# A change to a kernel

A Trainium2 kernel in Tile for eight cores. Each change is traced through the code before it is run; then its result is given, and at the end why.

## The inputs

From the reference program:

~~~python
kernel_name = 'mk_xattn_ffn_d2_seqx_r4_faa24a'
~~~

The reference program's inputs, by name, type and shape, before any split over the cores:

~~~text
x: bfloat16 [4, 512, 512]
ctx_512: bfloat16 [4, 512, 128]
L0_xattn_W_k: bfloat16 [128, 128]
L0_xattn_b_k: bfloat16 [128]
L0_xattn_ln_gamma: bfloat16 [512]
L0_xattn_ln_beta: bfloat16 [512]
L0_ffn_router_w: bfloat16 [16, 512]
L0_ffn_e_bias: bfloat16 [16]
L0_ffn_gate_up_proj: bfloat16 [16, 384, 512]
L0_ffn_down_proj: bfloat16 [16, 512, 192]
L0_ffn_shared_gate_w: bfloat16 [192, 512]
L0_ffn_shared_up_w: bfloat16 [192, 512]
L0_ffn_shared_down_w: bfloat16 [512, 192]
L1_xattn_Wq: bfloat16 [512, 512]
L1_xattn_Wkv_expand: bfloat16 [1024, 128]
L1_xattn_Wout: bfloat16 [512, 512]
L1_ffn_W1: bfloat16 [2048, 512]
L1_ffn_W2: bfloat16 [512, 2048]
~~~

## The kernel

This version passes the check below.

~~~python
import concourse.bass as bass
from concourse import mybir
F32 = mybir.dt.float32
BF = mybir.dt.bfloat16
I16 = mybir.dt.int16
ALU = mybir.AluOpType
ACTF = mybir.ActivationFunctionType
AX = mybir.AxisListType
ENG = mybir.EngineType
P = 128
NG = 8
ON_ACT = set()
NS = 4
F, L = 1, 0
ORDER = """
kv pr hF hF kv hL pr hF hL hL hF nb hL pr pr pr hF pr hL pr pr hF sdm rt g1 pr g0 pr d1 pr hF g2 hF d0 F8 F8
hF F8 F8 hF hL F0 F0 F0 g3 F1 F1 F1 F2 F0 d3 F2 F1 d2 F2 F0 d4 g4 g5 F1 F2 F3 F3 d5 F3 hL hL F2 hL L8 F3 hL mk
L8 L8 g6 F3 L0 L0 L0 L0 L1 L1 L1 L8 L1 F4 F4 F4 F5 F5 L0 F5 d7 F6 L2 L2 F6 F6 F4 F5 g7 L1 F4 L2 F5 F7 F7 F6 d6
L2 F7 F6 L3 L3 F7 L3 F7 L4 L4 L3 L2 L4 L5 eF L5 L5 aF L4 aF L3 L6 L6 L5 L6 L7 L6 L4 L7 L7 aF aF L5 L7 aF aF w2
L6 aF L7 eL pr aF aF aF w2 w2 aF aF aF aF aF aF aF aF aF aF aF aL pr aF aF aF aF aF aF pr aL aF aF aF aF aF aF
aF aL vF aF aF aF aL vF aF aF aF aF aF aL aL aF aF vF vF aF vF aF aL aL aL aL aL aL aL aL vF aL aL aL aL aL aL
aL aL vF aL aL aL vF aL aL aL aL vF vF aL aL aL aL aL aF aL aL aL aL aL aL aF vL fF aL vL fF aL vL vL fF fF vL
vL fF aL fF fF aL fF fF fL fL w2 nF fF fF nF fL fL nF fF nF fF sF fL fL fL fL fL fL fL fL nL nL nL nL fL nL nL
nL nL fL sL
"""
def input_shard_spec():
    return {
        "x": (("core_a", "core_b"), None, None),
        "ctx_512": (("core_a", "core_b"), None, None),
    }
def kernel(tc, ins, outs):
    nc = tc.nc
    out = outs[0][:, :, :]
    x_d = ins["x"][:, :, :]
    ctx_d = ins["ctx_512"][:, :, :]
    pid = nc.partition_id()
    par = pid % 2
    from contextlib import ExitStack
    with ExitStack() as st:
        W = st.enter_context(tc.sbuf_pool(name="w", bufs=1))
        WB = st.enter_context(tc.sbuf_pool(name="wb", bufs=1))
        S = st.enter_context(tc.sbuf_pool(name="s", bufs=2))
        R3 = st.enter_context(tc.sbuf_pool(name="r3", bufs=3))
        PS = st.enter_context(tc.psum_pool(name="ps", bufs=5))
        PA = st.enter_context(tc.psum_pool(name="pa", bufs=3))
        st.enter_context(tc.manual_schedule())
        def mm_ps(shape, dt=F32):
            return PS.tile(shape, dt, name="mm", tag="mm")
        def dmaT(dst, src):
            return nc.sync.dma_start_transpose(out=dst, in_=src)
        nat2 = WB.tile([P, 3072], BF, name="nat2", tag="guT", bufs=NG)
        ctxn = nat2[:, 0:512].rearrange("p (t k) -> p t k", k=P)
        Wkn = nat2[:, 512:640]
        sdn = nat2[:, 640:1408].rearrange("p (t k) -> p t k", k=192)
        rn = nat2[0:16, 1408:1920]
        g_row = nat2[:, 1920:2432]
        b_row = nat2[:, 2432:2944]
        nc.sync.dma_start(out=ctxn, in_=ctx_d[0].rearrange("(t p) k -> p t k", p=P))
        nc.sync.dma_start(out=Wkn, in_=ins["L0_xattn_W_k"][:, :])
        nat = WB.tile([P, 3, 1024], BF, name="nat", tag="guT", bufs=NG)
        sgn = nat[0:96, 1, :].rearrange("p (t k) -> p t k", k=512)
        nc.sync.dma_start(out=sgn, in_=ins["L0_ffn_shared_gate_w"][:, :].rearrange("(t p) k -> p t k", p=96))
        sun = nat[0:96, 2, :].rearrange("p (t k) -> p t k", k=512)
        nc.sync.dma_start(out=sun, in_=ins["L0_ffn_shared_up_w"][:, :].rearrange("(t p) k -> p t k", p=96))
        nc.sync.dma_start(out=sdn, in_=ins["L0_ffn_shared_down_w"][:, :].rearrange("(p t) k -> p t k", p=P))
        nc.sync.dma_start(out=rn, in_=ins["L0_ffn_router_w"][:, :])
        x_bf = W.tile([P, 2, 512], BF, name="x_bf")
        xv = x_d.rearrange("b (s i h) d -> i (b h) s d", s=2, h=2)
        for s in (F, L):
            nc.scalar.dma_start(out=x_bf[:, s, :], in_=xv[:, bass.ds(par, 1), s, :].rearrange("i o d -> i (o d)"))
        Wkvn = nat[:, 0, :].rearrange("p (t k) -> p t k", k=P)
        nc.scalar.dma_start(out=Wkvn, in_=ins["L1_xattn_Wkv_expand"][:, :].rearrange("(p t) k -> p t k", p=P))
        warm = W.tile([P, 1], F32, name="warm")
        nc.vector.memset(warm[:], 0.0)
        warm2 = W.tile([P, 1], F32, name="warm2")
        nc.scalar.activation(out=warm2[:], in_=warm[:], func=ACTF.Exp)
        ident = W.tile([P, P], BF, name="ident")
        nc.gpsimd.memset(ident[:], 1.0)
        nc.gpsimd.affine_select(out=ident[:], in_=ident[:], compare_op=ALU.is_equal, fill=0.0, base=0,
                                pattern=[[-1, P]], channel_multiplier=1)
        nc.gpsimd.dma_start(out=g_row, in_=ins["L0_xattn_ln_gamma"][:].unsqueeze(0).to_broadcast([P, 512]))
        nc.gpsimd.dma_start(out=b_row, in_=ins["L0_xattn_ln_beta"][:].unsqueeze(0).to_broadcast([P, 512]))
        eb_bf = W.tile([P, 16], BF, name="eb_bf")
        nc.gpsimd.dma_start(out=eb_bf[:], in_=ins["L0_ffn_e_bias"][:].unsqueeze(0).to_broadcast([P, 16]))
        gu_d = ins["L0_ffn_gate_up_proj"][:, :, :]
        dn_d = ins["L0_ffn_down_proj"][:, :, :].rearrange("e h i -> (e h) i")
        guT, dT, dR = [], [], []
        for p in range(8):
            g = WB.tile([P, 4, 768], BF, name="guT", tag="guT", bufs=NG)
            dmaT(g[:], gu_d[2 * p : 2 * p + 2].rearrange("e r k -> (e r) k"))
            guT.append(g)
            if p % 2 == 0:
                rows = dn_d[1024 * p : 1024 * p + 2048]
                dd = WB.tile([P, 2, 2048], BF, name="dT", tag="dT", bufs=4)
                dmaT(dd[:, 0:1, :], rows[:, 0:128])
                dmaT(dd[:, 1:2, :], rows[:, 64:192])
                for k in range(2):
                    dT.append(dd[:, 0, 1024 * k : 1024 * k + 1024])
                    dR.append(dd[:, 1, 1024 * k : 1024 * k + 1024])
        WqT = W.tile([P, 4, 512], BF, name="WqT")
        dmaT(WqT[:], ins["L1_xattn_Wq"][:, :])
        WoT = W.tile([P, 4, 512], BF, name="WoT")
        dmaT(WoT[:], ins["L1_xattn_Wout"][:, :])
        W1T = W.tile([P, 4, 2048], BF, name="W1T")
        for k in range(4):
            dmaT(W1T[:, :, 512 * k : 512 * k + 512], ins["L1_ffn_W1"][512 * k : 512 * k + 512, :])
        W2P = []
        def load_w2(k):
            t = WB.tile([P, 6, 512], BF, name="W2p", tag="guT", bufs=NG)
            dmaT(t[:, 0:4, :], ins["L1_ffn_W2"][:, 512 * k : 512 * k + 512])
            W2P.append(t)
        mhalf = W.tile([P, 1], F32, name="mhalf")
        nc.gpsimd.memset(mhalf[:], -0.5)
        one = W.tile([P, 1], BF, name="one")
        nc.gpsimd.memset(one[:], 1.0)
        wm = W.tile([P, 260], F32, name="wm")
        nc.gpsimd.memset(wm[:], 0.0)
        nc.gpsimd.affine_select(out=wm[:], in_=wm[:], compare_op=ALU.is_ge, fill=1e30, base=1,
                                pattern=[[-1, 260]], channel_multiplier=2)
        mask = W.tile([P, 512], F32, name="mask")
        nc.gpsimd.memset(mask[:, 0:256], 0.0)
        V = W.tile([P, 4, 16, 33], BF, name="V")
        nc.vector.memset(V[:], 1.0)
        def rpow(dst, src):
            nc.gpsimd.tensor_tensor(out=dst, in0=src, in1=mhalf[:], op=ALU.pow)
        def ln_stats(src, nm, mul):
            bs = S.tile([P, 6], F32, name="bs", tag=nm + "bs")
            nc.vector.bn_stats(out=bs[:], in_=src)
            mv = S.tile([P, 2], F32, name="mv", tag=nm + "mv")
            nc.vector.bn_aggr(out=mv[:], in_=bs[:])
            ve = S.tile([P, 1], F32, name="ve", tag=nm + "ve")
            c = 1.0 / (mul * mul)
            nc.vector.tensor_scalar(out=ve[:], in0=mv[:, 1:2], scalar1=c, scalar2=1e-5 * c, op0=ALU.mult, op1=ALU.add)
            rs = S.tile([P, 1], F32, name="rs", tag=nm + "rs")
            rpow(rs[:], ve[:])
            return mv, rs
        def norm(dst, src, mv, rs, nm):
            if nm in ON_ACT:
                nb = S.tile([P, 1], F32, name="nb")
                nc.vector.scalar_tensor_tensor(out=nb[:], in0=mv[:, 0:1], scalar=-1.0, in1=rs[:], op0=ALU.mult, op1=ALU.mult)
                nc.scalar.activation(out=dst, in_=src, func=ACTF.Identity, bias=nb[:], scale=rs[:])
            else:
                nc.vector.tensor_scalar(out=dst, in0=src, scalar1=mv[:, 0:1], scalar2=rs[:], op0=ALU.subtract, op1=ALU.mult)
        def ev(nm):
            return nc.scalar.copy if nm in ON_ACT else nc.vector.tensor_copy
        def transp_mm(src):
            tp = mm_ps([P, 4, P], BF)
            for c in range(4):
                nc.tensor.transpose(tp[:, c, :], src[:, c * P : (c + 1) * P], ident[:])
            return tp
        def transp_ev(tp, nm, eng):
            dst = S.tile([P, 4, P], BF, name="xT", tag="l2xT" if nm == "l2" else "xT")
            eng(out=dst[:], in_=tp[:])
            return dst
        def transp(src, nm, eng=None):
            tp = transp_mm(src)
            dst = S.tile([P, 4, P], BF, name="xT", tag="l2xT" if nm == "l2" else "xT")
            (eng or nc.vector.tensor_copy)(out=dst[:], in_=tp[:])
            return dst
        cwT = W.tile([P, 5, P], BF, name="cwT")
        ctxT = cwT[:, 0:4, :].rearrange("p t j -> p (t j)")
        WkT = cwT[:, 4, :]
        kvc = W.tile([P, 4, P], BF, name="kvc")
        kvcT = W.tile([P, 512], BF, name="kvcT")
        eb_row = W.tile([P, 16], F32, name="eb_row")
        rT = W.tile([P, 4, 16], BF, name="rT")
        def g_kv():
            tp = mm_ps([P, 5, P], BF)
            for t in range(4):
                nc.tensor.transpose(tp[:, t, :], ctxn[:, t, :], ident[:])
            nc.tensor.transpose(tp[:, 4, :], Wkn, ident[:])
            ms = mm_ps([P, 1])
            for t in range(4):
                nc.tensor.matmul(ms[:], lhsT=ctxn[:, t, :], rhs=one[:], start=(t == 0), stop=(t == 3))
            nc.vector.tensor_copy(out=cwT[:], in_=tp[:])
            mn = W.tile([P, 1], F32, name="mn")
            nc.vector.tensor_scalar(out=mn[:], in0=ms[:], scalar1=-1.0 / 512, scalar2=None, op0=ALU.mult)
            mhi = W.tile([P, 1], BF, name="mhi")
            nc.vector.tensor_copy(out=mhi[:], in_=mn[:])
            mlo = W.tile([P, 1], BF, name="mlo")
            nc.vector.tensor_tensor(out=mlo[:], in0=mn[:], in1=mhi[:], op=ALU.subtract)
            yield
            kvp = mm_ps([P, 4, P])
            for t in range(4):
                nc.tensor.matmul(kvp[:, t, :], lhsT=cwT[:, t, :], rhs=WkT, start=True, stop=False)
                nc.tensor.matmul(kvp[:, t, :], lhsT=mhi[:].to_broadcast([P, P]), rhs=WkT, start=False, stop=False)
                nc.tensor.matmul(kvp[:, t, :], lhsT=mlo[:].to_broadcast([P, P]), rhs=WkT, start=False, stop=True)
            nc.scalar.copy(out=kvc[:], in_=kvp[:])
            mk = mm_ps([P, 1])
            nc.tensor.matmul(mk[:], lhsT=WkT, rhs=mhi[:], start=True, stop=False)
            nc.tensor.matmul(mk[:], lhsT=WkT, rhs=mlo[:], start=False, stop=True)
            kvtp = mm_ps([P, 512])
            nc.tensor.matmul(kvtp[:], lhsT=WkT, rhs=ctxT, start=True, stop=True)
            mks = W.tile([P, 1], F32, name="mks")
            nc.vector.tensor_copy(out=mks[:], in_=mk[:])
            nc.vector.tensor_scalar(out=kvcT[:], in0=kvtp[:], scalar1=mks[:], scalar2=None, op0=ALU.add)
            yield
        x1, x2, x3, xT2, cwbs, acc = [None] * 2, [None] * 2, [None] * 2, [None] * 2, [None] * 2, [None] * 2
        def xt0(s):
            tp = mm_ps([P, 4, P], BF)
            for c in range(4):
                nc.tensor.transpose(tp[:, c, :], x_bf[:, s, c * P : (c + 1) * P], ident[:])
            t = S.tile([P, 4, P], BF, name="xT")
            nc.vector.tensor_copy(out=t[:], in_=tp[:])
            return t
        ve0 = [None, None]
        def x_var(s):
            bs = S.tile([P, 6], F32, name="bs0")
            nc.vector.bn_stats(out=bs[:], in_=x_bf[:, s, :])
            mv = S.tile([P, 2], F32, name="mv0")
            nc.vector.bn_aggr(out=mv[:], in_=bs[:])
            ve0[s] = S.tile([P, 1], F32, name="ve0")
            nc.vector.tensor_scalar(out=ve0[s][:], in0=mv[:, 1:2], scalar1=512e-6, scalar2=512e-11, op0=ALU.mult, op1=ALU.add)
        def g_head(s):
            xT = xt0(s)
            yield
            x_var(s)
            yield
            op_ = mm_ps([P, P])
            for c in range(4):
                nc.tensor.matmul(op_[:], lhsT=kvc[:, c, :], rhs=xT[:, c, :], start=(c == 0), stop=(c == 3))
            oT = S.tile([P, P], BF, name="oT")
            nc.vector.tensor_scalar(out=oT[:], in0=op_[:], scalar1=-1.0, scalar2=None, op0=ALU.mult)
            z = mm_ps([P, 512])
            nc.tensor.matmul(z[:], lhsT=oT[:], rhs=kvcT[:], start=True, stop=True)
            junk = S.tile([P, 512], BF, name="junk")
            ssq = S.tile([P, 1], F32, name="ssq")
            nc.scalar.activation(out=junk[:], in_=z[:], func=ACTF.Square, accum_out=ssq[:])
            yield
            ve2 = S.tile([P, 1], F32, name="ve2")
            nc.vector.scalar_tensor_tensor(out=ve2[:], in0=ssq[:], scalar=1.0 / 512, in1=ve0[s][:], op0=ALU.mult, op1=ALU.add)
            cf = S.tile([P, 1], F32, name="cf")
            rpow(cf[:], ve2[:])
            yield
            u = R3.tile([P, 512], F32, name="u", tag="sm", bufs=NS)
            nc.vector.scalar_tensor_tensor(out=u[:], in0=z[:], scalar=cf[:], in1=g_row, op0=ALU.mult, op1=ALU.mult)
            mx = S.tile([P, 1], F32, name="mx0")
            nc.vector.tensor_tensor_reduce(out=u[:], in0=u[:], in1=b_row, scale=1.0, scalar=3e38, op0=ALU.add, op1=ALU.min, accum_out=mx[:])
            es = S.tile([P, 1], F32, name="es0")
            nc.scalar.activation(out=u[:], in_=u[:], func=ACTF.Exp, bias=mx[:], scale=-1.0, accum_out=es[:])
            yield
            ri = S.tile([P, 1], F32, name="ri0")
            nc.vector.reciprocal(out=ri[:], in_=es[:])
            x1[s] = W.tile([P, 512], F32, name="xr", tag=f"xr{s}", bufs=2)
            nc.vector.scalar_tensor_tensor(out=x1[s][:], in0=u[:], scalar=ri[:], in1=x_bf[:, s, :], op0=ALU.mult, op1=ALU.add)
            mv, rs = ln_stats(x1[s][:], "l2", 1.0)
            yield
            xn = S.tile([P, 512], BF, name="xn")
            nc.vector.tensor_scalar(out=xn[:], in0=x1[s][:], scalar1=mv[:, 0:1], scalar2=rs[:], op0=ALU.subtract, op1=ALU.mult)
            xT2[s] = transp(xn[:], "l2", nc.vector.tensor_copy if s == F else nc.scalar.copy)
            yield
            xnf = R3.tile([P, 512], F32, name="xnf", tag="sm", bufs=NS)
            nc.vector.tensor_scalar(out=xnf[:], in0=x1[s][:], scalar1=mv[:, 0:1], scalar2=rs[:], op0=ALU.subtract, op1=ALU.mult)
            xlo = S.tile([P, 512], BF, name="xlo", tag="junk")
            nc.vector.tensor_tensor(out=xlo[:], in0=xnf[:], in1=xn[:], op=ALU.subtract)
            yield
            xloT = transp(xlo[:], "l2lo", nc.scalar.copy)
            lg = mm_ps([P, 16])
            for c in range(8):
                l = xT2[s] if c < 4 else xloT
                nc.tensor.matmul(lg[:], lhsT=l[:, c % 4, :], rhs=rT[:, c % 4, :], start=(c == 0), stop=(c == 7))
            en = S.tile([P, 16], F32, name="en")
            nc.scalar.activation(out=en[:], in_=lg[:], func=ACTF.Exp, scale=-1.0)
            yield
            nc.vector.tensor_scalar(out=en[:], in0=en[:], scalar1=1.0, scalar2=None, op0=ALU.add)
            sc = S.tile([P, 16], F32, name="sc")
            nc.vector.reciprocal(out=sc[:], in_=en[:])
            sel = S.tile([P, 16], F32, name="sel")
            nc.vector.tensor_tensor(out=sel[:], in0=sc[:], in1=eb_row, op=ALU.add)
            m8 = S.tile([P, 8], F32, name="m8")
            nc.vector.max(out=m8[:], in_=sel[:])
            nc.vector.tensor_copy(out=m8[:, 4:8], in_=m8[:, 0:4])
            sel2 = S.tile([P, 16], F32, name="sel2")
            nc.vector.match_replace(out=sel2[:], in_to_replace=m8[:], in_values=sel[:], imm_value=-3e38)
            msk = S.tile([P, 16], F32, name="msk")
            nc.vector.tensor_tensor(out=msk[:], in0=sel2[:], in1=sel[:], op=ALU.not_equal)
            ws = S.tile([P, 16], F32, name="ws")
            wsum = S.tile([P, 1], F32, name="wsum")
            nc.vector.tensor_tensor_reduce(out=ws[:], in0=msk[:], in1=sc[:], scale=1.0, scalar=1e-20, op0=ALU.mult, op1=ALU.add, accum_out=wsum[:])
            wr = S.tile([P, 1], F32, name="wr")
            nc.vector.reciprocal(out=wr[:], in_=wsum[:])
            cwb = S.tile([P, 16], BF, name="cwb")
            nc.vector.tensor_scalar(out=cwb[:], in0=ws[:], scalar1=wr[:], scalar2=0.5, op0=ALU.mult, op1=ALU.mult)
            cwbs[s] = cwb
            yield
        sgT = W.tile([P, 4, 192], BF, name="sgT")
        suT = W.tile([P, 4, 192], BF, name="suT")
        sd0 = W.tile([P, 512], BF, name="sd0")
        sd1 = W.tile([P, 512], BF, name="sd1")
        KT = W.tile([P, 4, 512], BF, name="KT")
        WkvT = W.tile([P, 1024], BF, name="WkvT")
        def g_prep():
            for src, dst in ((sgn, sgT), (sun, suT)):
                tp = mm_ps([P, 4, 192], BF)
                for c in range(4):
                    for t in range(2):
                        nc.tensor.transpose(tp[:, c, 96 * t : 96 * t + 96], src[:, t, c * P : (c + 1) * P], ident[0:96, 0:96])
                nc.scalar.copy(out=dst[:], in_=tp[:])
                yield
            for lo, dst in ((0, sd0), (64, sd1)):
                tp = mm_ps([P, 4, P], BF)
                for t in range(4):
                    nc.tensor.transpose(tp[:, t, :], sdn[:, t, lo : lo + 128], ident[:])
                nc.scalar.copy(out=dst[:].rearrange("p (i t) -> p t i", t=4), in_=tp[:])
                yield
            for k in range(2):
                tp = mm_ps([P, 4, P], BF)
                for t in range(4):
                    nc.tensor.transpose(tp[:, t, :], Wkvn[:, 4 * k + t, :], ident[:])
                nc.scalar.copy(out=WkvT[:].rearrange("p (i t) -> p t i", t=8)[:, 4 * k : 4 * k + 4, :], in_=tp[:])
                yield
            for c in range(4):
                kp = mm_ps([P, 512])
                nc.tensor.matmul(kp[:], lhsT=WkvT[:, c * P : (c + 1) * P], rhs=ctxT, start=True, stop=True)
                nc.scalar.copy(out=KT[:, c, :], in_=kp[:])
                yield
            for kt in range(4):
                vp = mm_ps([P, 16, 32])
                nc.tensor.matmul(vp[:].rearrange("p h d -> p (h d)"), lhsT=cwT[:, kt, :], rhs=WkvT[:, 512:1024], start=True, stop=True)
                nc.scalar.copy(out=V[:, kt, :, 0:32], in_=vp[:])
                yield
        rem = [None] * 8
        def load_rem_g(p):
            rm = WB.tile([P, 4, 2, P], BF, name="rem", tag="rem", bufs=8)
            gv = guT[p][:].rearrange("k c (e g f) -> k c e g f", e=2, g=2)
            for o in range(2):
                nc.gpsimd.tensor_copy(out=rm[:, :, o, :].rearrange("k c (e f) -> k c e f", e=2), in_=gv[:, :, :, o, 128:192])
            rem[p] = rm
        def load_rem_d(p):
            nc.gpsimd.tensor_copy(out=dR[p][0:64, 512:1024], in_=dR[p][64:128, 0:512])
        def load_rem(p):
            load_rem_g(p)
            load_rem_d(p)
        def gate_up(s, p):
            n = 2 if p == 8 else 3
            gp = mm_ps([P, n, P])
            up = mm_ps([P, n, P])
            gv = guT[p][:].rearrange("k c (e f) -> k c e f", e=2) if p < 8 else None
            for dst, o in ((gp, 0), (up, 192)):
                for m in range(n):
                    for c in range(4):
                        if p == 8:
                            l = (sgT if o == 0 else suT)[:, c, m * 64 : m * 64 + 128]
                        else:
                            l = gv[:, c, m, o : o + 128] if m < 2 else rem[p][:, c, o // 192, :]
                        nc.tensor.matmul(dst[:, m, :], lhsT=l, rhs=xT2[s][:, c, :], start=(c == 0), stop=(c == 3))
            return gp, up
        def g_unit(s, p):
            gp, up = gate_up(s, p)
            yield "gu"
            n = 2 if p == 8 else 3
            th = R3.tile([P, 3, P], F32, name="th", tag="sm", bufs=NS)
            nc.scalar.activation(out=th[:, 0:n, :], in_=gp[:], func=ACTF.Tanh, scale=0.5)
            yield "th"
            w = R3.tile([P, 3, P], BF, name="wt")
            t = R3.tile([P, 3, P], BF, name="t")
            if p == 8:
                nc.vector.tensor_scalar(out=w[:, 0:n, :], in0=th[:, 0:n, :], scalar1=0.5, scalar2=0.5, op0=ALU.mult, op1=ALU.add)
                nc.vector.tensor_tensor(out=t[:, 0:n, :], in0=w[:, 0:n, :], in1=gp[:], op=ALU.mult)
                h = R3.tile([P, 3, P], BF, name="h")
                nc.vector.tensor_tensor(out=h[:, 0:n, :], in0=t[:, 0:n, :], in1=up[:], op=ALU.mult)
            else:
                cp = mm_ps([P, 2, P])
                for m in range(2):
                    cw = cwbs[s][:, 2 * p + m : 2 * p + m + 1]
                    nc.tensor.matmul(cp[:, m, :], lhsT=cw.to_broadcast([P, P]), rhs=ident[:], start=True, stop=True)
                cb = R3.tile([P, 3, P], BF, name="cb")
                nc.scalar.copy(out=cb[:, 0:2, :], in_=cp[:])
                nc.scalar.copy(out=cb[0:64, 2, :], in_=cp[0:64, 0, :])
                nc.scalar.copy(out=cb[64:128, 2, :], in_=cp[64:128, 1, :])
                yield "cb"
                nc.vector.tensor_tensor(out=t[:], in0=cb[:], in1=gp[:], op=ALU.mult)
                nc.vector.tensor_tensor(out=w[:], in0=t[:], in1=up[:], op=ALU.mult)
                h = R3.tile([P, 3, P], BF, name="h")
                nc.vector.scalar_tensor_tensor(out=h[:], in0=th[:], scalar=1.0, in1=w[:], op0=ALU.add, op1=ALU.mult)
            yield "glue"
            down(s, p, h, p == 8, p == 7)
            yield "dn"
        def down(s, p, h, first, last):
            if first:
                acc[s] = PA.tile([P, 512], F32, name="acc", tag="acc")
            n = 2 if p == 8 else 3
            for m in range(n):
                if p == 8:
                    r = (sd0 if m == 0 else sd1)[:]
                else:
                    r = dT[p][:, m * 512 : (m + 1) * 512] if m < 2 else dR[p][:, 512:1024]
                nc.tensor.matmul(acc[s][:], lhsT=h[:, m, :], rhs=r, start=(first and m == 0), stop=(last and m == n - 1))
        def moe_end(s):
            x2[s] = W.tile([P, 512], F32, name="xr", tag=f"xr{s}", bufs=2)
            nc.vector.tensor_tensor(out=x2[s][:], in0=acc[s][:], in1=x1[s][:], op=ALU.add)
        SC = 32.0 ** -0.5
        avs, g_avs = [None, None], [None, None]
        def g_attn(s):
            nk = 256 * (s + 1)
            nkt = 2 * (s + 1)
            moff = 256 * (1 - s)
            per = 4 // (s + 1)
            mv, rs = ln_stats(x2[s][:], "l3", 1.0)
            yield "ln"
            xn = S.tile([P, 512], BF, name="xn")
            norm(xn[:], x2[s][:], mv, rs, f"l3x{s}")
            yield "xn"
            tp = transp_mm(xn[:])
            yield "tp"
            xT3 = transp_ev(tp, "l3", ev(f"l3t{s}"))
            yield "xT"
            qp = mm_ps([P, 4, P])
            for f in range(4):
                for c in range(4):
                    nc.tensor.matmul(qp[:, f, :], lhsT=WqT[:, c, f * P : (f + 1) * P], rhs=xT3[:, c, :], start=(c == 0), stop=(c == 3))
            yield "qm"
            qT = S.tile([P, 4, P], BF, name="qT")
            nc.scalar.activation(out=qT[:], in_=qp[:], func=ACTF.Copy, scale=-SC)
            yield "q"
            o = [PA.tile([P, 8, 33], F32, name="o", tag="acc") for _ in range(2)]
            ao = S.tile([P, 16, 32], BF, name="ao", tag="xn")
            def av(j, pT):
                for hh in range(per):
                    hd = per * j + hh
                    for kt in range(nkt):
                        nc.tensor.matmul(o[hd // 8][:, hd % 8, :], lhsT=pT[:, hh * nkt + kt, :], rhs=V[:, kt, hd, :], start=(kt == 0), stop=(kt == nkt - 1))
            def fin(k):
                rr = S.tile([P, 8, 1], F32, name="rr")
                nc.vector.reciprocal(out=rr[:], in_=o[k][:, :, 32:33])
                nc.vector.tensor_tensor(out=ao[:, 8 * k : 8 * k + 8, :], in0=o[k][:, :, 0:32], in1=rr[:].to_broadcast([P, 8, 32]), op=ALU.mult)
            avs[s] = [None] * (16 // per)
            def g_av():
                for j in range(16 // per):
                    av(j, avs[s][j])
                    yield
                    if (per * j + per) % 8 == 0:
                        fin((per * j) // 8)
                        yield
            g_avs[s] = g_av()
            for j in range(16 // per):
                pg = R3.tile([P, 1024], BF, name="pg")
                for hh in range(per):
                    hd = per * j + hh
                    sp = mm_ps([P, 512])
                    r = slice(32 * (hd % 4), 32 * (hd % 4) + 32)
                    nc.tensor.matmul(sp[:, 0:nk], lhsT=qT[r, hd // 4, :], rhs=KT[r, hd // 4, 0:nk], start=True, stop=True)
                    sm = R3.tile([P, 512], F32, name="sm", bufs=NS)
                    mx = R3.tile([P, 1], F32, name="mx")
                    nc.vector.tensor_tensor_reduce(out=sm[:, 0:nk], in0=sp[:, 0:nk], in1=mask[:, moff : moff + nk], scale=1.0,
                                                   scalar=3e38, op0=ALU.add, op1=ALU.min, accum_out=mx[:])
                    yield "m"
                    nc.scalar.activation(out=pg[:, hh * nk : (hh + 1) * nk], in_=sm[:, 0:nk], func=ACTF.Exp, bias=mx[:], scale=-1.0)
                    yield "h"
                pT = R3.tile([P, 8, P], BF, name="pT", bufs=4)
                dmaT(pT[:], pg[:])
                avs[s][j] = pT
                yield "T"
            aoT = transp(ao[:].rearrange("p h d -> p (h d)"), "ao", ev(f"aot{s}"))
            yield "ao"
            yp = mm_ps([P, 512])
            for c in range(4):
                nc.tensor.matmul(yp[:], lhsT=aoT[:, c, :], rhs=WoT[:, c, :], start=(c == 0), stop=(c == 3))
            x3[s] = W.tile([P, 512], F32, name="xr", tag=f"xr{s}", bufs=2)
            nc.vector.tensor_tensor(out=x3[s][:], in0=yp[:], in1=x2[s][:], op=ALU.add)
            yield "out"
        mines = [None, None]
        g_dns = [None, None]
        def g_ffn(s):
            mv, rs = ln_stats(x3[s][:], "l4", 10.0)
            yield "ln"
            xn = S.tile([P, 512], BF, name="xn")
            norm(xn[:], x3[s][:], mv, rs, f"l4x{s}")
            yield "xn"
            tp = transp_mm(xn[:])
            yield "tp"
            xT4 = transp_ev(tp, "l4", ev(f"l4t{s}"))
            yield "xT"
            fo = PA.tile([P, 512], F32, name="fo", tag="acc")
            nh = 1 if s == F else 2
            hw = 512 // nh
            pend = []
            def g_dn():
                for h in range(nh):
                    c = slice(hw * h, hw * h + hw)
                    for g in range(4):
                        for k in range(4):
                            f = 4 * g + k
                            nc.tensor.matmul(fo[:, c], lhsT=pend[g][:, k, :], rhs=W2P[f // 4][:, f % 4, c], start=(f == 0), stop=(f == 15))
                        yield
            g_dns[s] = g_dn()
            for g in range(4):
                fp = mm_ps([P, 4, P])
                for k in range(4):
                    f = 4 * g + k
                    for c in range(4):
                        nc.tensor.matmul(fp[:, k, :], lhsT=W1T[:, c, f * P : (f + 1) * P], rhs=xT4[:, c, :], start=(c == 0), stop=(c == 3))
                q = R3.tile([P, 4, P], I16, name="q", bufs=4)
                nc.vector.tensor_scalar(out=q[:], in0=fp[:], scalar1=32767.0, scalar2=-32768.0, op0=ALU.min, op1=ALU.max)
                yield "up"
                a = R3.tile([P, 4, P], BF, name="a", bufs=4)
                nc.scalar.activation(out=a[:], in_=q[:], func=ACTF.Gelu_apprx_tanh, scale=0.1)
                pend.append(a)
                yield "g"
            mines[s] = []
            for h in range(nh):
                c = slice(hw * h, hw * h + hw)
                mines[s].append(W.tile([P, hw], BF, name=f"mine{s}{h}"))
                nc.vector.tensor_tensor(out=mines[s][h][:], in0=fo[:, c], in1=x3[s][:, c], op=ALU.add)
                yield "end"
        def send(s):
            n = len(mines[s])
            w = 512 // n
            every = WB.tile([P, n, 8, w], BF, name="every", tag="dT", bufs=4)
            with tc.collective(replica_groups=[list(range(8))], shared_outs=[every[:]], sems=n) as cc:
                incs = [cc.remote_dma_broadcast_einops(every[:, h], mines[s][h][:], remote_sem=cc.sems[h], repeat="R p f -> S p R f")
                        for h in range(n)]
                for h in range(n):
                    cc.wait_inc(cc.sems[h], incs[h], acquire=[every[:, h]])
            if n == 1:
                ov = out.rearrange("b (s i h) d -> s i b (h d)", s=2, h=2)[s]
                nc.sync.dma_start(out=ov, in_=every[:, 0].rearrange("p (b h) d -> p b (h d)", h=2))
            else:
                ov = out.rearrange("b (s i h) d -> s h i b d", s=2, h=2)[s]
                for h in range(n):
                    for k, q in enumerate((nc.sync, nc.scalar)):
                        q.dma_start(out=ov[k][:, :, w * h : w * h + w], in_=every[:, h].rearrange("p (b h) d -> p h b d", h=2)[:, k])
        def once(f, *a):
            f(*a)
            yield
        def rt():
            nc.vector.tensor_copy(out=eb_row[:], in_=eb_bf[:])
            rp = mm_ps([P, 4, 16], BF)
            for c in range(4):
                nc.tensor.transpose(rp[:, c, :], rn[:, c * P : (c + 1) * P], ident[0:16, 0:16])
            nc.vector.tensor_copy(out=rT[:], in_=rp[:])
        def g_w2():
            for k in range(4):
                load_w2(k)
                yield
        T = {
            "kv": g_kv(),
            "pr": g_prep(),
            "w2": g_w2(),
            "rt": once(rt),
            "nb": once(lambda: nc.vector.tensor_scalar(out=b_row, in0=b_row, scalar1=-1.0, scalar2=None, op0=ALU.mult)),
            "mk": once(lambda: nc.vector.tensor_copy(out=mask[:, 256:512], in_=wm[:, bass.ds(1 - par, 256)])),
            "sdm": once(lambda: nc.gpsimd.memset(sd1[0:64, :], 0.0)),
        }
        for s, n in ((F, "F"), (L, "L")):
            T["h" + n] = g_head(s)
            T["a" + n] = g_attn(s)
            T["f" + n] = g_ffn(s)
            T["e" + n] = once(moe_end, s)
            T["s" + n] = once(send, s)
            for p in range(9):
                T[n + str(p)] = g_unit(s, p)
        for p in range(8):
            T["g%d" % p] = once(load_rem_g, p)
            T["d%d" % p] = once(load_rem_d, p)
        for w in ORDER.split():
            if w[0] == "v":
                next(g_avs["LF".index(w[1])])
            elif w[0] == "n" and w != "nb":
                next(g_dns["LF".index(w[1])])
            else:
                next(T[w])
~~~

## The check

Each version is built for the chip and then run in the instruction-level simulator with its race detector on. The run must end, and the outputs must be finite and agree with the reference within bounds. A version can fail by a data race, a semaphore race, a deadlock, NaN or inf, wrong values, a read of memory that it has not written, or a refusal by the build. The simulator fills memory that was never written with NaN and refuses most reads of bytes that still belong to an earlier tile. Tile gives a tile its slot at its first write; tiles of one tag take their slots in the order in which the code first writes them, while other ready work may be reordered; a deadlock over slots is found when the kernel is built.

## Change 1, to the kernel above

~~~diff
--- before.py
+++ after.py
@@ -13,15 +13,14 @@
 NS = 4
 F, L = 1, 0
 ORDER = """
-kv pr hF hF kv hL pr hF hL hL hF nb hL pr pr pr hF pr hL pr pr hF sdm rt g1 pr g0 pr d1 pr hF g2 hF d0 F8 F8
-hF F8 F8 hF hL F0 F0 F0 g3 F1 F1 F1 F2 F0 d3 F2 F1 d2 F2 F0 d4 g4 g5 F1 F2 F3 F3 d5 F3 hL hL F2 hL L8 F3 hL mk
-L8 L8 g6 F3 L0 L0 L0 L0 L1 L1 L1 L8 L1 F4 F4 F4 F5 F5 L0 F5 d7 F6 L2 L2 F6 F6 F4 F5 g7 L1 F4 L2 F5 F7 F7 F6 d6
-L2 F7 F6 L3 L3 F7 L3 F7 L4 L4 L3 L2 L4 L5 eF L5 L5 aF L4 aF L3 L6 L6 L5 L6 L7 L6 L4 L7 L7 aF aF L5 L7 aF aF w2
-L6 aF L7 eL pr aF aF aF w2 w2 aF aF aF aF aF aF aF aF aF aF aF aL pr aF aF aF aF aF aF pr aL aF aF aF aF aF aF
-aF aL vF aF aF aF aL vF aF aF aF aF aF aL aL aF aF vF vF aF vF aF aL aL aL aL aL aL aL aL vF aL aL aL aL aL aL
-aL aL vF aL aL aL vF aL aL aL aL vF vF aL aL aL aL aL aF aL aL aL aL aL aL aF vL fF aL vL fF aL vL vL fF fF vL
-vL fF aL fF fF aL fF fF fL fL w2 nF fF fF nF fL fL nF fF nF fF sF fL fL fL fL fL fL fL fL nL nL nL nL fL nL nL
-nL nL fL sL
+kv pr hF hF kv hL pr hF hL hL hF nb hL pr pr hF hL hF sdm rt g1 g0 hF g2 hF F8 F8 hF F8 F8 hF hL F0 F0 F0 g3
+F1 F1 F1 F2 F0 F2 F1 F2 F0 g4 g5 F1 F2 F3 F3 F3 hL hL F2 hL L8 F3 hL mk L8 L8 g6 F3 L0 L0 L0 L0 L1 L1 L1 L8 L1
+F4 F4 F4 F5 F5 L0 F5 F6 L2 L2 F6 F6 F4 F5 g7 L1 F4 L2 F5 pr pr pr pr pr pr pr pr F7 F7 F6 L2 F7 F6 L3 L3 F7 L3
+F7 L4 L4 L3 L2 L4 L5 eF L5 L5 aF L4 aF L3 L6 L6 L5 L6 L7 L6 L4 L7 L7 aF aF L5 L7 aF aF w2 L6 aF L7 eL aF aF aF
+w2 w2 aF aF aF aF aF aF aF aF aF aF aF aL aF aF aF aF aF aF aL aF aF aF aF aF aF aF aL vF aF aF aF aL vF aF aF
+aF aF aF aL aL aF aF vF vF aF vF aF aL aL aL aL aL aL aL aL vF aL aL aL aL aL aL aL aL vF aL aL aL vF aL aL aL
+aL vF vF aL aL aL aL aL aF aL aL aL aL aL aL aF vL fF aL vL fF aL vL vL fF fF vL vL fF aL fF fF aL fF fF fL fL
+w2 nF fF fF nF fL fL nF fF nF fF sF fL fL fL fL fL fL fL fL nL nL nL nL fL nL nL nL nL fL sL
 """
 def input_shard_spec():
     return {
@@ -68,8 +67,6 @@
         xv = x_d.rearrange("b (s i h) d -> i (b h) s d", s=2, h=2)
         for s in (F, L):
             nc.scalar.dma_start(out=x_bf[:, s, :], in_=xv[:, bass.ds(par, 1), s, :].rearrange("i o d -> i (o d)"))
-        Wkvn = nat[:, 0, :].rearrange("p (t k) -> p t k", k=P)
-        nc.scalar.dma_start(out=Wkvn, in_=ins["L1_xattn_Wkv_expand"][:, :].rearrange("(p t) k -> p t k", p=P))
         warm = W.tile([P, 1], F32, name="warm")
         nc.vector.memset(warm[:], 0.0)
         warm2 = W.tile([P, 1], F32, name="warm2")
@@ -93,10 +90,15 @@
                 rows = dn_d[1024 * p : 1024 * p + 2048]
                 dd = WB.tile([P, 2, 2048], BF, name="dT", tag="dT", bufs=4)
                 dmaT(dd[:, 0:1, :], rows[:, 0:128])
-                dmaT(dd[:, 1:2, :], rows[:, 64:192])
+                for e in range(2):
+                    for k in range(2):
+                        r0 = 1024 * k + 512 * e
+                        dmaT(dd[64 * e : 64 * e + 64, 1:2, 512 * k : 512 * k + 512], rows[r0 : r0 + 512, 128:192])
                 for k in range(2):
                     dT.append(dd[:, 0, 1024 * k : 1024 * k + 1024])
-                    dR.append(dd[:, 1, 1024 * k : 1024 * k + 1024])
+                    dR.append(dd[:, 1, 512 * k : 512 * k + 512])
+        WkvT = W.tile([P, 1024], BF, name="WkvT")
+        dmaT(WkvT[:].unsqueeze(1), ins["L1_xattn_Wkv_expand"][:, :])
         WqT = W.tile([P, 4, 512], BF, name="WqT")
         dmaT(WqT[:], ins["L1_xattn_Wq"][:, :])
         WoT = W.tile([P, 4, 512], BF, name="WoT")
@@ -288,7 +290,6 @@
         sd0 = W.tile([P, 512], BF, name="sd0")
         sd1 = W.tile([P, 512], BF, name="sd1")
         KT = W.tile([P, 4, 512], BF, name="KT")
-        WkvT = W.tile([P, 1024], BF, name="WkvT")
         def g_prep():
             for src, dst in ((sgn, sgT), (sun, suT)):
                 tp = mm_ps([P, 4, 192], BF)
@@ -302,12 +303,6 @@
                 for t in range(4):
                     nc.tensor.transpose(tp[:, t, :], sdn[:, t, lo : lo + 128], ident[:])
                 nc.scalar.copy(out=dst[:].rearrange("p (i t) -> p t i", t=4), in_=tp[:])
-                yield
-            for k in range(2):
-                tp = mm_ps([P, 4, P], BF)
-                for t in range(4):
-                    nc.tensor.transpose(tp[:, t, :], Wkvn[:, 4 * k + t, :], ident[:])
-                nc.scalar.copy(out=WkvT[:].rearrange("p (i t) -> p t i", t=8)[:, 4 * k : 4 * k + 4, :], in_=tp[:])
                 yield
             for c in range(4):
                 kp = mm_ps([P, 512])
@@ -326,18 +321,13 @@
             for o in range(2):
                 nc.gpsimd.tensor_copy(out=rm[:, :, o, :].rearrange("k c (e f) -> k c e f", e=2), in_=gv[:, :, :, o, 128:192])
             rem[p] = rm
-        def load_rem_d(p):
-            nc.gpsimd.tensor_copy(out=dR[p][0:64, 512:1024], in_=dR[p][64:128, 0:512])
-        def load_rem(p):
-            load_rem_g(p)
-            load_rem_d(p)
         def gate_up(s, p):
             n = 2 if p == 8 else 3
             gp = mm_ps([P, n, P])
             up = mm_ps([P, n, P])
             gv = guT[p][:].rearrange("k c (e f) -> k c e f", e=2) if p < 8 else None
-            for dst, o in ((gp, 0), (up, 192)):
-                for m in range(n):
+            for ms in (range(2), range(2, n)):
+                for dst, o, m in [(d, o, m) for d, o in ((gp, 0), (up, 192)) for m in ms]:
                     for c in range(4):
                         if p == 8:
                             l = (sgT if o == 0 else suT)[:, c, m * 64 : m * 64 + 128]
@@ -384,7 +374,7 @@
                 if p == 8:
                     r = (sd0 if m == 0 else sd1)[:]
                 else:
-                    r = dT[p][:, m * 512 : (m + 1) * 512] if m < 2 else dR[p][:, 512:1024]
+                    r = dT[p][:, m * 512 : (m + 1) * 512] if m < 2 else dR[p]
                 nc.tensor.matmul(acc[s][:], lhsT=h[:, m, :], rhs=r, start=(first and m == 0), stop=(last and m == n - 1))
         def moe_end(s):
             x2[s] = W.tile([P, 512], F32, name="xr", tag=f"xr{s}", bufs=2)
@@ -552,7 +542,6 @@
                 T[n + str(p)] = g_unit(s, p)
         for p in range(8):
             T["g%d" % p] = once(load_rem_g, p)
-            T["d%d" % p] = once(load_rem_d, p)
         for w in ORDER.split():
             if w[0] == "v":
                 next(g_avs["LF".index(w[1])])
~~~

### Trace

1. The diff, in order.
- ORDER: all `d0`..`d7` tokens go, two `pr` go, and eight `pr` are gathered after `L2 F5` and before `F7 F7`.
- `Wkvn` and its scalar-queue load go, so `nat[:, 0, :]` is no longer written.
- The second transpose of each `dd` becomes four smaller ones, and the `dR` views become 512 wide.
- `WkvT` is created earlier and filled by `dmaT`. Its later allocation and two PE transpose rounds in `g_prep` go.
- `load_rem_d`, `load_rem` and the `d%d` entries of `T` go.
- `gate_up` writes m = 0, 1 of both `gp` and `up` before m = 2 of either.
- `down` reads `dR[p]` whole.

2. Generator counts. `g_prep` now yields 2 (sgT, suT) + 2 (sd0, sd1) + 4 (KT) + 4 (V) = 12. ORDER has `pr` at "kv pr", "hL pr", "pr pr", then eight in a run: 12. No `next` runs past the end. `hF` appears ten times against ten yields. `F8` has 4 tokens for gu, th, glue, dn. F0 has 5, and F7 has 5 ("F7 F7", "F7", "F7", "F7"). No `d` token remains that would look up a missing key.

3. Is `sdm` still behind the copy that fills `sd1`? `nc.gpsimd.memset(sd1[0:64, :], 0.0)` must follow the fourth `pr`. The order reads "pr(1) … pr(2) … pr(3) pr(4) hF hL hF sdm". The copy comes first and the memset second, and F8's `down`, which reads `sd1`, comes later still. Closed.

4. Values of the remainder. Before, partition j of the second plane held column 64 + j, so partitions 64..127 held columns 128..191, and `load_rem_d` moved the first expert to partitions 0..63. Now `r0 = 1024 * k + 512 * e`.
- e=0, k=0: rows 0..511, columns 128..191, to partitions 0..63, free 0..511.
- e=0, k=1: rows 1024..1535, to partitions 0..63, free 512..1023.
- e=1, k=0: rows 512..1023, to partitions 64..127, free 0..511.
- e=1, k=1: rows 1536..2047, to partitions 64..127, free 512..1023.

`dR` takes `dd[:, 1, 512 * k : 512 * k + 512]`, which holds expert 2p on the low half and 2p+1 on the high half. The weights agree: `cb[0:64, 2, :]` comes from `cp[0:64, 0, :]` and `cb[64:128, 2, :]` from `cp[64:128, 1, :]`. Free positions 1024..2047 of plane 1 are never written, and no line reads them, since `down` uses only `dR[p]`. The operand is [128, 512], as before.

5. Is a 64-column transpose legal? The source is `rows[r0 : r0 + 512, 128:192]`, [512, 64] in two-byte elements, and the destination is [64, 1, 512] in SBUF. The Trainium skill's DMA page asks for an SBUF destination, a two-byte dtype, a partition dim that is a multiple of 16, 32-byte alignment and an HWDGE issuer. 64 and 512 are multiples of 16. The free starts are 0 or 1024 bytes into a plane that starts 4096 bytes into its tile. The issuer is `nc.sync`.

The same page says that an input with a free dim under 128 can fall back to a rearranged access pattern, inefficient but working. As single elements that is 64 × 512 = 32,768 runs. The destination's slowest dim is 64 and the source's, once rearranged, is also 64, so k = 16 and each engine gets 2,048 descriptors plus one, far below 65,535. What the builder does with the size-1 middle dim and 64 partitions in this path is not printed. This is an open risk of refusal, with no printed line that forces it.

6. `WkvT` values. The old path loaded `Wkvn[p, t, k]` = row 8p + t and wrote `WkvT` through "(i t)", giving `WkvT[k, 8i + t]` = row 8i + t. The new `dmaT(WkvT[:].unsqueeze(1), …)` has destination [128, 1, 1024] and source [1024, 128], the same form as `dd[:, 0:1, :]` with 128 columns. Element [k, r] is row r, column k. Same contents, written under the same name before KT and V read it.

7. Can the sync queue wait in a circle? `WkvT` is issued after `guT[6]` and `guT[7]`, which need the slots of `nat2` and `nat` (tag guT, 8 slots). `nat` is released by pr 1 and 2. `nat2` is released by kv, pr 4, rt and the fifth steps of hF and hL (`g_row`, `b_row`), whose last, hL 5, stands before `sdm`. The first reader of `WkvT` is pr 5, much later in every queue. The load of `Wkvn` into `nat` is gone, and nothing reads plane 0. No cycle.

8. PSUM slots at the eight `pr`. At "L2 F5 pr", F6 has done gu, th, cb and L2 has done gu, th, cb. Their glue is still to come, so four of the five mm tiles are held. Each `kp` or `vp` is written by PE and emptied by `nc.scalar.copy`, so a fifth slot can serve all eight.

If slots rotated instead, with tiles F6gp, F6up, L2gp, L2up, F6cp, L2cp, then kp0 would wait for F6up and kp1 for L2gp. Both are released by glue on VectorE, which needs only th and cb already issued. Nothing in `pr` uses VectorE. The `h` slots that glue needs are freed by the downs of L1, F4 and F5, issued before the run. No circle.

9. Does the new loop in `gate_up` add one? PE now waits for `up`'s slot before writing m = 2 of `gp`, so th waits as well. At F7, "F7 F7 F6 L2": `up` needs F6's glue, whose th and cb precede F7's th on ScalarE, and whose VectorE work needs nothing from F7. An older cb issued after this th would have its PE matmul after `up` anyway, so the earlier loop would have stuck there too. Each m group still runs c = 0..3 uninterrupted with start at c = 0, and groups sharing a bank use disjoint columns; a later start clears bits, not finished data. For p = 8, `range(2, 2)` is empty. Closed.

10. KT and V order. All eight pr stand before the first `aF`. `V` is set to one by VectorE at the start, and pr overwrites only columns 0..31, so column 32 keeps its one. `every` still takes dT slots at 8192 bytes, the size of `dd`, after all downs. Closed.

11. Weighing. Values, slots and order hold through every printed line. The riskiest new access is the transpose of 64 columns into half the partitions. It keeps the listed constraints, and the narrow-input fallback covers its width; the remainder layout closes at `dR.append(dd[:, 1, 512 * k : 512 * k + 512])`. The forecast is a pass, with a refusal of that transpose by the build as the main alternative.

Verdict before the run: it passes the check (chance of passing: 60 in 100).

### Result

The version passed the check.

## Why change 1 passed

A near version deadlocked:

~~~text
concourse.bass_interp.DeadlockException: Deadlock detected!
Tile guT_181 (needed by I-182, InstDmaTransposeAnt from kernel.py::49) is waiting for a slot of tag 'guT' (without tag= or offset=, a tile's tag is its name) of pool 'wb' (bufs=8); all of that tag's slots are held by guT_143, guT_151, guT_153, guT_161, guT_163, guT_171, guT_173, nat2_121.
If the tiles on a line above must be live at the same time, raise bufs= for their tag or give some of them another tag.
Core 0, ins I-184, InstDmaTransposeAnt from kernel.py::49 deadlocked waiting for instruction I-182, InstDmaTransposeAnt from kernel.py::49 to start in instruction I-184
[cut]
~~~

From that version to this one:

~~~diff
--- before.py
+++ after.py
@@ -14,9 +14,9 @@
 F, L = 1, 0
 ORDER = """
-kv pr hF hF kv hL pr hF hL hL hF nb hL pr pr hF hL pr pr hF sdm rt g1 pr g0 pr pr hF g2 hF F8 F8 hF F8 F8 hF
-hL F0 F0 F0 g3 F1 F1 F1 F2 F0 F2 F1 F2 F0 g4 g5 F1 F2 F3 F3 F3 hL hL F2 hL L8 F3 hL mk L8 L8 g6 F3 L0 L0 L0 L0
-L1 L1 L1 L8 L1 F4 F4 F4 F5 F5 L0 F5 F6 L2 L2 F6 F6 F4 F5 g7 L1 F4 L2 F5 F7 F7 F6 L2 F7 F6 L3 L3 F7 L3 F7 L4 L4
-L3 L2 L4 L5 eF L5 L5 aF L4 aF L3 L6 L6 L5 L6 L7 L6 L4 L7 L7 aF aF L5 L7 aF aF w2 L6 aF L7 eL pr aF aF aF w2 w2
-aF aF aF aF aF aF aF aF aF aF aF aL pr aF aF aF aF aF aF pr aL aF aF aF aF aF aF aF aL vF aF aF aF aL vF aF aF
+kv pr hF hF kv hL pr hF hL hL hF nb hL pr pr hF hL hF sdm rt g1 g0 hF g2 hF F8 F8 hF F8 F8 hF hL F0 F0 F0 g3
+F1 F1 F1 F2 F0 F2 F1 F2 F0 g4 g5 F1 F2 F3 F3 F3 hL hL F2 hL L8 F3 hL mk L8 L8 g6 F3 L0 L0 L0 L0 L1 L1 L1 L8 L1
+F4 F4 F4 F5 F5 L0 F5 F6 L2 L2 F6 F6 F4 F5 g7 L1 F4 L2 F5 pr pr pr pr pr pr pr pr F7 F7 F6 L2 F7 F6 L3 L3 F7 L3
+F7 L4 L4 L3 L2 L4 L5 eF L5 L5 aF L4 aF L3 L6 L6 L5 L6 L7 L6 L4 L7 L7 aF aF L5 L7 aF aF w2 L6 aF L7 eL aF aF aF
+w2 w2 aF aF aF aF aF aF aF aF aF aF aF aL aF aF aF aF aF aF aL aF aF aF aF aF aF aF aL vF aF aF aF aL vF aF aF
 aF aF aF aL aL aF aF vF vF aF vF aF aL aL aL aL aL aL aL aL vF aL aL aL aL aL aL aL aL vF aL aL aL vF aL aL aL
 aL vF vF aL aL aL aL aL aF aL aL aL aL aL aL aF vL fF aL vL fF aL vL vL fF fF vL vL fF aL fF fF aL fF fF fL fL
~~~

The riskiest change is that `WkvT` now arrives by sync-queue transpose, issued after the transposes into the last `guT` tiles. `nat2`, `nat` and eight `guT` tiles share eight slots, so the last `guT` needs `nat2`'s slot. That slot is free only after the last read of `nat2`, including `rn`, which `rt` transposes on TensorE.

The near version's ORDER reads "nb hL pr pr hF hL pr pr hF sdm rt". Its fifth and sixth `pr` are KT matmuls reading `WkvT`, ahead of `rt` on TensorE. They wait for `WkvT`, which is behind the last `guT` on the sync queue. That `guT` waits for `nat2`, and `nat2` waits for `rt`, queued behind those matmuls.

The message matches: `guT_181` waits while seven `guT` tiles and `nat2_121` hold every slot, and I-184 (likely the `WkvT` transpose; the message does not name it) waits for I-182 to start.

The passing ORDER has "pr pr hF hL hF sdm rt" and places the eight later `pr` after "L2 F5". Thus `rt` and every other `nat2` reader precede the first read of `WkvT`. The rule comes from the code's ORDER under `manual_schedule` and from the message.

On a chip. No chip run of this version is shown, and a pass in the simulator leaves that open.

The trace in hindsight. The forecast was right. Step 7 decided it: it lists `nat2`'s releases, `rt` among them, and closes on the first reader of `WkvT`, the fifth `pr`, coming later. The near version shows that this placement is what matters. Step 5 left open whether the build accepts the 64-column transposes into half the partitions; the pass settles that for build and simulator only. Step 8's slot rotation was hypothetical and no circle arose.

To carry over. When an operand's load moves onto an in-order queue behind a tile waiting for a shared slot, check that every engine's last read of that slot's holder is issued before that engine's first read of the new operand.
